# A change to a kernel

A Trainium2 kernel in raw Bass. Each change is traced through the code before it is run; then its result is given, and at the end why.

## The inputs

From the reference program:

~~~python
kernel_name = 'mk_xattn_ffn_d1_seqx_r4_b2c291'
~~~

The reference program's inputs, by name, type and shape:

~~~text
x: float32 [32, 128, 256]
ctx_1024: float32 [32, 128, 256]
itok_BxS_8_8191: int32 [32, 128]
itok_BxS2_1_8191: int32 [32, 128]
mask_BxSxS2_if1: int32 [32, 128, 128]
L0_xattn_W_q: float32 [256, 256]
L0_xattn_W_k: float32 [256, 256]
L0_xattn_W_v: float32 [256, 256]
L0_xattn_W_o: float32 [256, 256]
L0_ffn_W_exp: float32 [256, 1024]
L0_ffn_b_exp: float32 [1024]
L0_ffn_up_weights: float32 [10, 512, 2, 2]
L0_ffn_up_bias: float32 [1024]
L0_ffn_down_weights: float32 [10, 512, 2, 2]
L0_ffn_W_con: float32 [1024, 256]
L0_ffn_b_con: float32 [256]
L0_ffn_down_bias: float32 [256]
~~~

## The kernel

This version passes the check below. Parts that the changes do not touch are left out, as marked.

~~~python
from collections import namedtuple
from contextlib import ExitStack
import concourse.bass as bass
from concourse import mybir
ALU = mybir.AluOpType
ACT = mybir.ActivationFunctionType
AX_X = mybir.AxisListType.X
F32 = mybir.dt.float32
F32R = mybir.dt.float32r
BF16 = mybir.dt.bfloat16
I32 = mybir.dt.int32
P = 128
BATCHES = 32
DM = 256
KD = DM // P
HEADS, HD = 16, 16
HID = 1024
HC = HID // P
GB = 4
G = BATCHES // GB
GT = GB * P
BLOCK_STAGES = 7
MIX_STAGES = 3
PARTS = 3
HH = 8
VW = 32
EPS = 1e-5
MASKED = -(2.0 ** 100)
SCORE_ROWS = 6 * HD + 2 * PARTS
# ... lines 30 to 33 left out
FACTOR_N = HC * (2 ** (BLOCK_STAGES + 1) - 2)
# ... lines 35 to 37 left out
def build(nc, x, ctx_t, masks, pos, slopes, w_attn, w_exp_t, w_con, up_bias, out_bias,
          up_factors, down_factors, up_mix, down_mix, ones, out):
    part_scr = nc.dram_tensor("part_scr", (2, 2, PARTS, DM, GT), BF16).ap()
    pos_scr = nc.dram_tensor("pos_scr", (2, PARTS, P, GT), BF16).ap()
    max_scr = nc.dram_tensor("max_scr", (GB, PARTS * HEADS, P), BF16).ap()
    with ExitStack() as stack:
# ... lines 44 to 47 left out
        def region(name, *lives):
            tensors, size = [], 0
            for n, life in enumerate(lives):
                words = 0
                with ExitStack() as at_start:
                    for m, (shape, dt) in enumerate(life):
                        tensors.append(at_start.enter_context(nc.sbuf_tensor(f"{name}_{n}_{m}", [P, *shape], dt)))
                        count = 1
                        for d in shape:
                            count *= d
                        words += count // 2 if dt == BF16 else count
                size = max(size, words)
            sb(name, [P, size])
            return tensors
        ident = sb("ident", [P, P])
# ... lines 63 to 66 left out
        bias_sum = sb("bias_sum", [P, DM])
        mixw = [sb(f"mixw{d}", [P, MIX_STAGES, HC // 2, 4]) for d in range(2)]
# ... lines 69 to 73 left out
        w_oh = sb("w_oh", [P, KD, DM], F32R)
        w_ol = sb("w_ol", [P, KD, DM], F32R)
# ... lines 76 to 81 left out
        ah = sb("ah", [P, KD, GT], F32R)
        al = sb("al", [P, KD, GT], F32R)
        heads_t = [sb(f"heads_t{i}", [P, 512]) for i in range(2)]
        den = sb("den", [P, 2, HEADS])
        recip = sb("recip", [P, 2, HEADS])
        attn = sb("attn", [P, GB, DM])
        values_1 = sb("values1", [P, GB, HEADS, VW])
        mix_tmp = sb("mix_tmp", [P, MIX_TMP, DM + 1])
# ... lines 90 to 99 stand in the diff
        stack_ = ((HEADS, GT), BF16)
        (q_stack_0, k_stack_0, values_0, w2h, w2l, gh, gl, gf, x_res, y_out) = region(
            "attend_mem", [stack_, stack_, ((GB, HEADS, VW), F32)],
            [*[((HC, DM), F32R)] * 2, *[((2, GT), F32R)] * 2, ((2, GT), F32), *[((GB, DM), F32)] * 2])
        (q_stack_1, k_stack_1, wa, posi, posf, posr, posp, slope, outb) = region(
            "odd_stack_mem", [stack_, stack_],
            [((4, KD, DM), F32), ((2, GT), I32), ((2, GT), F32), ((2, GT), F32), ((2, PARTS, GT), BF16), ((2,), F32),
             ((2, DM), F32)])
# ... lines 108 to 110 left out
        psum = stack.enter_context(nc.psum_tensor("psum", [P, 8, 512], F32))
# ... lines 112 to 114 left out
        wc_in = sem("wc_in")
# ... lines 116 to 125 left out
        w_split = sem("w_split")
        pos_val, pos_hi, pos_rest, pos_mid, pos_split = (sem(f"pos_{n}") for n in ("val", "hi", "rest", "mid", "split"))
        pos_stored = sem("pos_stored")
        grow = sem("grow")
        pre_full = sem("pre_full")
        pre_free = sem("pre_free")
        mix_first = sem("mix_first")
        mix_out = sem("mix_out")
        made_full = sem("made_full")
        made_high = sem("made_high")
        made_free = sem("made_free")
# ... lines 137 to 139 left out
        slot_full = [sem(f"slot_full{s}") for s in range(2)]
        half_full = [sem(f"half_full{s}") for s in range(2)]
        slot_free = [sem(f"slot_free{s}") for s in range(2)]
# ... lines 143 to 151 left out
        part1_done, rest_done, part2_done, parts_done, parts_stored = (
            sem(n) for n in ("part1_done", "rest_done", "part2_done", "parts_done", "parts_stored"))
# ... lines 154 to 170 left out
        stored = sem("stored")
        Group = namedtuple("Group", "n start turn")
        FIRST_STEP, LOOP_STEP, LOOP_TURNS, LAST_STEP = -2, 1, 2, G
# ... lines 174 to 180 stand in the diff
            table, done = {}, 0
            for step in range(FIRST_STEP, LAST_STEP + 1):
                for name, stage, number in uses:
# ... lines 184 to 194 stand in the diff
            for n, g in here:
                turn_table[n, g] = (turned + (len(here) == 2 and n == "rows"), len(here))
            turned += GB * len(here)
# ... lines 198 to 208 left out
        def wait(eng, s, value):
            if not (isinstance(value, int) and value <= 0):
                eng.wait_ge(s, value)
        def wait_apart(eng, s, value):
            if isinstance(value, int):
                wait(eng, s, value)
            else:
                eng.wait_ge(s, value)
                eng.sem_inc(waits_passed, 1)
# ... lines 218 to 227 left out
        def norm_stats(g, batches):
            xg = x_all[:, bass.ds(GB * g, GB), :]
            for b in batches:
                last = nc.vector.bn_stats(stats[:, b, :], xg[:, b, :])
                if b == GB - 1:
                    last.then_inc(stats_done, 1)
        def norm_measure(dve, n):
            wait_apart(dve, stats_done, n + 1)
            for b in range(GB):
                last = nc.vector.bn_aggr(mean_var[:, b, :], stats[:, b, :])
            last.then_inc(var_done, 1)
        def norm_apply(dve, g, n, batches=range(GB)):
# ... lines 240 to 242 left out
            for b in batches:
                last = nc.vector.tensor_scalar(xn[:, b, :], xg[:, b, :], mean_var[:, b, 0:1], rstd[:, b:b + 1],
                                               ALU.subtract, ALU.mult)
                if b == GB - 1:
                    last.then_inc(xn_done, 1)
# ... lines 248 to 252 left out
        def mixes():
            for d, (bufs, plan) in ((1, ([mix_spare[:, :, 0:DM], down_a], MIX_DOWN)), (0, ([mix_spare, wet], MIX_UP))):
# ... lines 255 to 260 left out
        all_mixes = list(enumerate(mixes()))
        N_MIX = len(all_mixes) // 2
        STAGE_MIX = N_MIX // MIX_STAGES
        def mix_turn(butterfly, i):
            if butterfly == "down mixes" and i >= 2:
                return all_mixes[4 * (i - 2):4 * (i - 1)]
            if butterfly == "up mixes":
                return all_mixes[N_MIX + 3 * i:N_MIX + 3 * (i + 1)]
            return []
        def mix_source_ready(eng, n):
# ... lines 271 to 276 stand in the diff
                eng.wait_ge(mix_out, n)
        last_block = (BLOCK_STAGES - 1) % 2
        SLOT = [psum[:, 0:2, :], psum[:, 2:4, :]]
        PV, TURN = psum[:, 4, :], psum[:, 5, :]
# ... lines 281 to 291 stand in the diff
            else:
                eng.wait_ge(slot_full[s], use(s, name, g) + 1)
        def round_of(g):
            return g.start // 2 + g.turn
        with nc.Block() as block:
            @block.sync
            def _(sp):
# ... lines 299 to 304 left out
                def max_rows_in(g, b):
# ... lines 306 to 309 left out
                    sp.dma_start(q_stack[g.start % 2][SCORE_ROWS:SCORE_ROWS_M, :, b * P:(b + 1) * P],
                                 max_scr[b].rearrange("(a h) n -> a h n", a=PARTS)).then_inc(max_in[b], 16)
                def load_stacks(g, attend, half):
                    r = g.start % 2
                    if half == 0:
                        if g.start == 0:
                            sp.wait_ge(pos_stored, 32)
                        if g.start == 1:
                            sp.wait_ge(w_split, 4)
                            load_ones(1)
                        wait_apart(sp, parts_stored, 64 * (g.n + 1))
                    if attend is not None:
                        wait_apart(sp, slot_full[0], use(0, "exp", attend) + GB * (half + 1))
                    tok = HALF_TOKENS[half]
                    for side, st, pieces in ((0, q_stack[r], [(0, 0, 3), (3, 0, 2), (5, 0, 1)]),
                                             (1, k_stack[r], [(0, 0, 1), (1, 0, 1), (2, 0, 1), (3, 1, 1),
                                                              (4, 1, 1), (5, 2, 1)])):
                        scr = part_scr[r, side].rearrange("a (i h) n -> (a i) h n", h=HEADS)
# ... lines 328 to 330 left out
                        row = 6 * HD + (PARTS if side == 0 else 0)
                        sp.dma_start(st[row:row + PARTS, :, tok], pos_scr[side][:, bass.ds(HEADS * g.n, HEADS), tok])\
                            .then_inc(stack_in[r][half], 16)
# ... lines 334 to 344 stand in the diff
                        if value and b in (0, 2):
                            load_stacks(value, attend, b // 2)
# ... lines 347 to 356 stand in the diff
                        sp.dma_start(mask_raw[:].rearrange("p s b n -> p (s b) n"),
                                     masks[bass.ds(g.n, 1)].rearrange("g p s b n -> p (g s b) n"))\
                            .then_inc(mask_in, 16)
                        if g.start + 1 < G:
# ... lines 361 to 366 stand in the diff
                        for n in range(4):
                            wait_apart(sp, parts_done, 4 * g.n + n + 1)
                            side, m = n // 2, n % 2
                            sp.dma_start(part_scr[r, side, :, m * P:(m + 1) * P, :].rearrange("a p n -> p a n"),
                                         parts[:, n]).then_inc(parts_stored, 16)
# ... lines 372 to 386 left out
                for r in range(2):
                    for half in range(2):
                        sp.wait_ge(stack_in[r][half], 16 * STACK_DMAS * G // 2)
                for b in range(GB):
                    sp.wait_ge(max_in[b], 16 * G)
            @block.gpsimd
            def _(pool):
                nc.gpsimd.memset(neg_half[:, :], -0.5).then_inc(ident_ready, 1)
                nc.gpsimd.memset(ident[:, :], 0.0).then_inc(ident_ready, 1)
                pool.wait_ge(ident_ready, 2)
                nc.gpsimd.affine_select(out=ident[:, :], in_=ident[:, :], compare_op=ALU.not_equal, fill=1.0,
                                        base=0, pattern=[[-1, P]], channel_multiplier=1).then_inc(ident_ready, 1)
                pool.wait_ge(ident_ready, 3)
                nc.gpsimd.tensor_copy(ident_bf[:, :], ident[:, :]).then_inc(ident_ready, 1)
# ... lines 401 to 407 stand in the diff
                    wait_apart(pool, m_zero, n)
                    nc.gpsimd.tensor_tensor(t[:, 2], nm, t[:, 1], ALU.add).then_inc(m_safe, 1)
                    wait_apart(pool, m_safe, n)
# ... lines 411 to 418 left out
                def step(butterfly, maxima, attend, project, value):
                    for b in range(GB):
                        if maxima:
                            split_max(maxima, b)
                        if project and b == 1:
                            norm_rstd(pool, project.n)
                    if butterfly == "products":
                        norm_rstd(pool, G)
# ... lines 427 to 439 left out
            def _(act):
                def exp(g, i):
                    act.wait_ge(slot_full[0], use(0, "exp", g) + i + 1)
                    if i >= 2:
                        act.wait_ge(pv_full, 8 * g.n + i - 1)
                    nc.scalar.activation(exps[i % 2][:].rearrange("p h n -> p (h n)"),
                                         SLOT[0].rearrange("p a n -> p (a n)"), ACT.Exp).then_inc(slot_free[0], 1)
# ... lines 447 to 451 left out
                def take_values(g, c):
# ... lines 453 to 456 left out
                    if c == 1:
                        out_.then_inc(slot_free[1], 1)
# ... lines 459 to 466 left out
                def second_part(g, n):
                    s, count = ((rest_done, g.n), (slot_free[0], use(0, "query", g)),
                                *((pair_free[m], at(pair_table, "key", g)) for m in range(2)))[n]
                    act.wait_ge(s, count + 1)
                    nc.scalar.activation(parts[:, n, 1], rest[:, n % 2], ACT.Copy).then_inc(part2_done, 1)
                def take_blocks(n):
                    if n == 0:
                        act.wait_ge(mix_out, N_MIX)
                    act.wait_ge(pre_full, n + 1)
                    nc.scalar.activation(mix_spare[:, 2 * n:2 * n + 2, :], SLOT[0][:, :, 0:DM + 1], ACT.Copy)\
                        .then_inc(pre_free, 1)
                def take_product(n):
                    act.wait_ge(made_full, n + 1)
                    nc.scalar.activation(made_pieces[n][0], SLOT[1].rearrange("p a n -> p (a n)"), ACT.Copy)\
                        .then_inc(made_high, 1)
# ... lines 482 to 484 left out
                def step(butterfly, maxima, attend, project, value):
                    for i in range(2 * GB):
                        if attend:
                            exp(attend, i)
                        if maxima and i in (4, 6):
                            take_rows(maxima, i // 2 - 2)
                        for n, (src, dst, a, b, o, wfirst, wsecond) in mix_turn(butterfly, i):
                            mix_source_ready(act, n)
                            if n >= MIX_TMP:
# ... lines 494 to 505 stand in the diff
                        take_values(value, 0)
                    if project:
                        for c in range(2):
# ... lines 509 to 519 stand in the diff
                            nc.scalar.activation(ch[:, c], ctx_raw[:, c], ACT.Copy).then_inc(ctx_high, 1)
                    if attend:
                        for c in range(2):
                            act.wait_ge(pair_full[c], at(pair_table, "attn", attend) + 1)
                            nc.scalar.activation(ah[:, c, :], PAIR_BANK[c], ACT.Copy).then_inc(a_high, 1)
                    if butterfly == "down mixes":
                        take_blocks(2)
                        take_blocks(3)
                    if project:
                        wait(act, parts_stored, 64 * project.n)
# ... lines 530 to 533 left out
                        second_part(project, 3)
                pipeline(act, step)
            @block.vector
            def _(dve):
# ... lines 538 to 547 stand in the diff
                def normalise(g, b):
                    n = 4 * g.n + b + 1
                    dve.wait_ge(turn_full, turn_at("heads", g, b) + 1)
                    nc.vector.tensor_scalar(den[:, b % 2], turned[:, :, HD], 1.0, None, ALU.add)\
# ... lines 552 to 558 left out
                def make_rest(g, n):
                    dve.wait_ge(part1_done, 4 * g.n + n + 1)
                    wait(dve, parts_done, 4 * g.n + n - 1)
                    src = SLOT[0][:, n, :] if n < 2 else PAIR_BANK[n - 2]
                    nc.vector.scalar_tensor_tensor(rest[:, n % 2], src, HD ** -0.5 if n < 2 else 1.0,
                                                   parts[:, n, 0], ALU.mult, ALU.subtract)\
                        .then_inc((rest_done, slot_free[0], *pair_free)[n], 1)
                def grow_blocks(d, k):
                    done = d * (BLOCK_STAGES - 1) + k - 1
                    if k == 1:
                        dve.wait_ge(factors_in, 16 * (d + 1))
                        if d == 1:
                            dve.wait_ge(pre_full, HC // 2)
                        prev = factors[:, 0:FACTOR_AT[1]].rearrange("p (c j) -> p c j", c=HC)
                    else:
                        dve.wait_ge(grow, done)
                        prev = blocks[(k - 1) % 2].rearrange("p c j -> p (c j)")[:, 0:HC * 2 ** k]\
                            .rearrange("p (c j) -> p c j", c=HC)
                    n = 2 ** k
                    fac = factors[:, FACTOR_AT[k]:FACTOR_AT[k] + 2 * HC * n].rearrange("p (c o j) -> p c o j", c=HC, o=2)
                    dst = blocks[k % 2].rearrange("p c j -> p (c j)")[:, 0:2 * HC * n].rearrange(
                        "p (c o j) -> p c o j", c=HC, o=2)
                    nc.vector.tensor_tensor(dst, prev[:, :, None, :].to_broadcast([P, HC, 2, n]), fac, ALU.mult)\
                        .then_inc(grow, 1)
                def split_product_low(n):
                    dve.wait_ge(made_high, n + 1)
                    high, low = made_pieces[n]
                    nc.vector.tensor_tensor(low, SLOT[1].rearrange("p a n -> p (a n)"), high.bitcast(F32), ALU.subtract)\
                        .then_inc(made_free, 1)
                def split_weight(w):
                    dve.wait_ge(w_high, w + 1)
                    nc.vector.tensor_tensor(w_low_part[w][:], wa[:, w], w_high_part[w][:].bitcast(F32), ALU.subtract)\
                        .then_inc(w_split, 1)
                def split_positions():
                    dve.wait_ge(pos_in, 48)
                    for side in range(2):
                        nc.vector.tensor_scalar(posf[:, side], posi[:, side], slope[:, side:side + 1], None,
                                                ALU.mult).then_inc(pos_val, 1)
                    dve.wait_ge(pos_val, 2)
                    nc.vector.tensor_copy(posp[:, :, 0], posf[:]).then_inc(pos_hi, 1)
                    dve.wait_ge(pos_hi, 1)
                    nc.vector.tensor_tensor(posr[:], posf[:], posp[:, :, 0], ALU.subtract).then_inc(pos_rest, 1)
                    dve.wait_ge(pos_rest, 1)
                    nc.vector.tensor_copy(posp[:, :, 1], posr[:]).then_inc(pos_mid, 1)
                    dve.wait_ge(pos_mid, 1)
                    nc.vector.tensor_tensor(bias_sum[:], outb[:, 0], outb[:, 1], ALU.add).then_inc(bias_ready, 1)
                    nc.vector.tensor_tensor(posp[:, :, 2], posr[:], posp[:, :, 1], ALU.subtract).then_inc(pos_split, 1)
                def step(butterfly, maxima, attend, project, value):
# ... lines 607 to 616 stand in the diff
                            norm_stats(project.n, [i])
# ... lines 618 to 650 stand in the diff
                                                          ALU.subtract)
                            if c == 1:
                                low.then_inc(slot_free[0], 1)
# ... lines 654 to 656 left out
                            .then_inc(ctx_split[1], 1)
                    if attend:
                        for c in range(2):
# ... lines 660 to 674 stand in the diff
                            xg = x_all[:, bass.ds(GB * attend.n + 2 * c, 2), :].rearrange("p b n -> p (b n)")
                            out_ = nc.vector.tensor_tensor(xg, SLOT[1][:, c, :], xg, ALU.add)
                            if c == 1:
                                out_.then_inc(slot_free[1], 1)
                pipeline(dve, step)
            @block.tensor
            def _(pe):
                pe.wait_ge(ident_ready, 4)
                def score_half(slot, count, r, i, rows, transposed):
                    b, s = divmod(i, 2)
                    wait(pe, slot_free[slot], count)
                    keep, move = (k_stack[r], q_stack[r]) if transposed else (q_stack[r], k_stack[r])
                    tok = slice(b * P, (b + 1) * P)
                    for q in range(2):
                        dst = SLOT[slot][:, q, :]
                        nc.tensor.matmul(dst.rearrange("p (h n) -> p h n", n=P), ident_bf[:, :],
                                         mask_add[r][:, int(transposed), b:b + 1, :].to_broadcast([P, 4, P]),
                                         start=True, stop=False, skip_group_check=True)
                        for j in range(4):
                            h = s * HH + 4 * q + j
                            last = nc.tensor.matmul(dst[:, j * P:(j + 1) * P], keep[0:rows, h, tok],
                                                    move[0:rows, h, tok], start=False, stop=(j == 3),
                                                    skip_group_check=True)
                    last.then_inc(slot_full[slot], 1)
                def weigh(g, i):
                    b, s = divmod(i, 2)
                    pe.wait_ge(slot_free[0], use(0, "exp", g) + i + 1)
                    if s == 0 and b:
                        pe.wait_ge(pv_free, 4 * g.n + b)
                    for k in range(HH):
                        h = s * HH + k
                        j = k % 4
                        last = nc.tensor.matmul(PV[VW * j:VW * (j + 1), (h // 4) * P:(h // 4 + 1) * P],
                                                values[g.start % 2][:, b, h, :], exps[s][:, k, :], start=True, stop=True)
                    last.then_inc(pv_full, 1)
                def turn_heads(g, b):
                    pe.wait_ge(pv_free, 4 * g.n + b + 1)
                    wait(pe, turn_free, turn_at("heads", g, b))
                    for q in range(4):
                        last = nc.tensor.transpose(TURN[:, q * P:(q + 1) * P],
                                                   heads_t[b % 2][:, q * P:(q + 1) * P], ident[:, :])
                    last.then_inc(turn_full, 1)
                def turn_attn(g, b):
                    pe.wait_ge(turn_free, turn_at("heads", g, b) + 1)
                    for c in range(2):
                        if b == 0:
                            wait(pe, pair_free[c], at(pair_table, "attn", g))
                        last = nc.tensor.transpose(PAIR_BANK[c][:, b * P:(b + 1) * P],
                                                   attn[:, b, c * P:(c + 1) * P], ident[:, :])
                        if b == GB - 1:
                            last.then_inc(pair_full[c], 1)
# ... lines 726 to 731 left out
                def split_product(dst, pairs, first_in_bank):
                    terms = [(l, r_) for (lh, ll), (rh, rl) in pairs for l, r_ in ((lh, rh), (ll, rh), (lh, rl))]
                    for i, (l, r_) in enumerate(terms):
                        last = nc.tensor.matmul(dst, l, r_, start=(first_in_bank and i == 0),
                                                stop=(i == len(terms) - 1), skip_group_check=True)
                    return last
# ... lines 738 to 743 stand in the diff
                                             [((a_h[:, k, tok], a_l[:, k, tok]), (w_high_part[w][:, k, :], w_low_part[w][:, k, :]))
                                              for k in range(KD)], j == 0)
                    last.then_inc((half_full, slot_full)[c][1], 1)
                def projection(dst, m, w, a_h, a_l):
                    cols = slice(m * P, (m + 1) * P)
                    return split_product(dst, [((w_high_part[w][:, k, cols], w_low_part[w][:, k, cols]), (a_h[:, k, :], a_l[:, k, :]))
                                               for k in range(KD)], True)
                def turn_tokens(g):
                    pe.wait_ge(xn_done, g.n + 1)
                    wait(pe, slot_free[0], use(0, "turn_x", g))
                    for c in range(2):
                        for b in range(GB):
                            last = nc.tensor.transpose(SLOT[0][:, c, b * P:(b + 1) * P], xn[:, b, c * P:(c + 1) * P],
                                                       ident[:, :])
                        last.then_inc((half_full, slot_full)[c][0], 1)
                def exp_blocks(g, n):
                    if n == 0:
                        pe.wait_ge(wet_in, 16)
                        pe.wait_ge(grow, BLOCK_STAGES - 1)
                        pe.wait_ge(slot_free[0], use(0, "exp", g) + 2 * GB)
                    else:
                        pe.wait_ge(pre_free, n)
                    for c in range(2):
                        last = nc.tensor.matmul(SLOT[0][:, c, 0:DM + 1], blocks[last_block][:, 2 * n + c, :],
# ... lines 768 to 789 stand in the diff
                                                        down_a[:, c, :], start=(j == 0), stop=True, skip_group_check=True)
                    last.then_inc(made_full, 1)
                def step(butterfly, maxima, attend, project, value):
                    if butterfly == "up mixes":
                        pe.wait_ge(pre_free, HC // 2)
                    if maxima and maxima.start == 0:
                        pe.wait_ge(ones_in[0], 32)
                    if maxima and maxima.start == 1:
                        pe.wait_ge(ones_in[1], 32)
                    if maxima:
                        pe.wait_ge(mask_ready, maxima.n + 1)
                    for i in range(2 * GB + 3):
                        b, s = divmod(i, 2)
                        if attend and i < 2 * GB:
                            if s == 0:
                                pe.wait_ge(max_in[b], 16 * (attend.n + 1))
                            score_half(0, use(0, "exp", attend) + i, attend.start % 2, i, SCORE_ROWS_M, True)
# ... lines 807 to 813 stand in the diff
                            turn_max(maxima, b - 2)
                        if attend and s == 0 and b >= 2:
# ... lines 816 to 852 stand in the diff
        Y = [psum[:, 4 + c, :] for c in range(2)]
        with nc.Block() as block:
            @block.sync
            def _(sp):
                with sp.Fori(0, G) as g:
                    wait_apart(sp, y_done, 2 * g + 2)
                    sp.dma_start(out[bass.ds(GB * g, GB)].rearrange("b p n -> p b n"), y_out[:]).then_inc(stored, 16)
                sp.wait_ge(stored, 16 * G)
            @block.gpsimd
            def _(pool):
                def residual(g):
                    wait_apart(pool, stored, 16 * g)
                    nc.gpsimd.tensor_tensor(x_res[:], x_all[:, bass.ds(GB * g, GB), :],
                                            bias_sum[:, None, :].to_broadcast([P, GB, DM]), ALU.add)\
                        .then_inc(res_ready, 1)
                residual(0)
                with pool.Fori(1, G) as g:
                    norm_rstd(pool, g + G)
# ... lines 871 to 922 left out
            def _(pe):
                def turn_tokens(g):
                    pe.wait_ge(xn_done, g + 1 + G)
                    for c in range(2):
                        wait(pe, t_free[c], g)
                        for b in range(GB):
                            last = nc.tensor.transpose(T[c][:, b * P:(b + 1) * P], xn[:, b, c * P:(c + 1) * P],
                                                       ident[:, :])
                        last.then_inc(t_full[c], 1)
                def up(g, c):
# ... lines 933 to 936 left out
                    for k in range(KD):
                        for w, t in ((w1h, xh), (w1l, xh), (w1h, xl)):
                            last = nc.tensor.matmul(HB[c % 2], w[:, k, cols], t[:, k, :], start=(n == 0),
                                                    stop=(n == 5))
                            n += 1
                    last.then_inc(h_full, 1)
                def down(g, c):
                    pe.wait_ge(g_split, 8 * g + c + 1)
                    for b in range(GB):
                        tok = slice(b * P, (b + 1) * P)
                        for i, (t, w) in enumerate(((gh, w2h), (gl, w2h), (gh, w2l))):
                            last = nc.tensor.matmul(Y[b // 2][:, (b % 2) * DM:(b % 2 + 1) * DM], t[:, c % 2, tok],
                                                    w[:, c, :], start=(c == 0 and i == 0 and b % 2 == 0),
                                                    stop=(c == HC - 1 and i == 2), skip_group_check=True)
                    last.then_inc(ffn_used, 1)
# ... lines 952 to 1022 left out
~~~

## The check

Each version is built for the chip and then run in the instruction-level simulator with its race detector on. The run must end, and the outputs must be finite and agree with the reference within bounds. A version can fail by a data race, a semaphore race, a deadlock, NaN or inf, wrong values, a read of memory that it has not written, or a refusal by the build. The simulator fills memory that was never written with NaN and refuses most reads of bytes that still belong to an earlier tile.

## Change 1, to the kernel above

~~~diff
--- before.py
+++ after.py
@@ -90,10 +90,10 @@
         tokens = ((KD, GT), F32R)
         weight = ((KD, DM), F32R)
         (xn, xh, xl, rest, ctx_raw, parts, w_qh, w_ql, w_kh, w_kl,
-         factors, mix_spare, wet, down_a, block0, block1) = region(
+         mix_spare, factors, wet, down_a, block0, block1) = region(
             "project_mem",
             [((GB, DM), F32), tokens, tokens, ((2, GT), F32), ((KD, GT), F32), ((4, PARTS, GT), BF16), *[weight] * 4],
-            [((FACTOR_N,), F32), ((HC, DM + 1), F32), ((HC, DM + 1), F32), ((HC, DM), F32), *[((HC, P), F32)] * 2])
+            [((HC, DM + 1), F32), ((FACTOR_N,), F32), ((HC, DM + 1), F32), ((HC, DM), F32), *[((HC, P), F32)] * 2])
         blocks = [block0, block1]
         (w_vh, w_vl, ch, cl, mask_raw, w1h, w1l) = region(
             "value_mem", [weight, weight, tokens, tokens, ((2, GB, P), I32)], [((KD, HID), F32R)] * 2)
@@ -174,7 +174,7 @@
         BUTTERFLIES = {G - 2: "down mixes", G - 1: "up mixes", G: "products"}
         def stages(step):
             return [g if 0 <= g < G else None for g in (step, step - 1, step + 2, step + 1)]
-        SCORE_T = [("exp", 1, 2 * GB), ("turn_x", 2, 1), ("query", 2, 1)]
+        SCORE_T = [("exp", 1, 2 * GB), ("max", 0, 0), ("turn_x", 2, 1), ("query", 2, 1)]
         SCORE = [("max", 0, 2 * GB), ("value", 3, 1), ("output", 1, 1)]
         PAIR = [("attn", 1, 1), ("key", 2, 1)]
         def counts(uses):
@@ -184,11 +184,11 @@
                     g = stages(step)[stage]
                     if g is not None:
                         table[name, g] = done
-                        done += number
+                        done += GB if (name, g) == ("max", 0) else number
             return table
         slot_table = [counts(SCORE_T), counts(SCORE)]
         pair_table = counts(PAIR)
-        half_table = [counts(t[1:]) for t in (SCORE_T, SCORE)]
+        half_table = [counts([use for use in t if use[2] == 1]) for t in (SCORE_T, SCORE)]
         turn_table, turned = {}, 0
         for step in range(FIRST_STEP, LAST_STEP + 1):
             here = [(n, g) for n, g in zip(("rows", "heads"), stages(step)) if g is not None]
@@ -271,6 +271,7 @@
             if n == 0:
                 eng.wait_ge(small_in, 48)
                 eng.wait_ge(wc_in, 16)
+                eng.wait_ge(parts_stored, 64 * G)
             elif n == N_MIX:
                 eng.wait_ge(pre_free, HC // 2)
             elif n % STAGE_MIX == 0:
@@ -281,11 +282,13 @@
         PAIR_BANK = [psum[:, 6, :], psum[:, 7, :]]
         HALF_TOKENS = [slice(0, GT // 2), slice(GT // 2, GT)]
         flat = "p a b -> p (a b)"
-        made_pieces = [(blocks[1 - last_block].rearrange(flat), None)]
-        made_pieces += [(w1h[:, k, :], w1l[:, k, :]) for k in range(KD)]
+        made_pieces = [(w1h[:, k, :], w1l[:, k, :]) for k in range(KD)]
+        made_pieces += [(blocks[1 - last_block].rearrange(flat), None)]
         made_pieces += [tuple(w[:, c:c + HC // 2, :].rearrange(flat) for w in (w2h, w2l)) for c in (0, HC // 2)]
         def use(s, name, g):
             return at(slot_table[s], name, g)
+        def max_use(g, i):
+            return (i % 2, use(i % 2, "max", g) + i // 2) if g.start == 0 else (1, use(1, "max", g) + i)
         def bank_is_full(eng, s, name, g, c):
             if c == 0:
                 eng.wait_ge(half_full[s], at(half_table[s], name, g) + 1)
@@ -334,11 +337,14 @@
                 def step(butterfly, maxima, attend, project, value):
                     if butterfly == "down mixes":
                         sp.wait_ge(parts_stored, 64 * G)
-                        sp.dma_start(mix_spare[:, :, 0:DM], w_con).then_inc(wc_in, 16)
                         sp.dma_start(factors[:], up_factors).then_inc(factors_in, 16)
                         sp.dma_start(wet[:], w_exp_t).then_inc(wet_in, 16)
                     if project and project.start + 1 < G:
                         load_x(project.n + 1, (project.start + 1) % 2)
+                    if project and project.start == 1:
+                        sp.wait_ge(pos_split, 1)
+                        for side in range(2):
+                            sp.dma_start(pos_scr[side].rearrange("a p n -> p a n"), posp[:, side]).then_inc(pos_stored, 16)
                     for b in range(GB):
                         if maxima:
                             max_rows_in(maxima, b)
@@ -347,10 +353,6 @@
                     if butterfly == "down mixes":
                         sp.wait_ge(grow, BLOCK_STAGES - 1)
                         sp.dma_start(factors[:], down_factors).then_inc(factors_in, 16)
-                    if project and project.start == 0:
-                        sp.wait_ge(pos_split, 1)
-                        for side in range(2):
-                            sp.dma_start(pos_scr[side].rearrange("a p n -> p a n"), posp[:, side]).then_inc(pos_stored, 16)
                     if project:
                         g = project
                         wait_apart(sp, mask_ready, g.n)
@@ -361,6 +363,9 @@
                             for half in range(2):
                                 wait_apart(sp, ctx_split[half], g.n + 1)
                             load_ctx(g.n + 1)
+                        if g.start == G - 1:
+                            sp.wait_ge(slot_full[0], use(0, "query", g) + 1)
+                            sp.dma_start(mix_spare[:, :, 0:DM], w_con).then_inc(wc_in, 16)
                         r = g.start % 2
                         for half in range(2):
                             wait_apart(sp, stack_in[r][half], 16 * STACK_DMAS * round_of(g))
@@ -401,7 +406,7 @@
                 def split_max(g, b):
                     n = 4 * g.n + b + 1
                     nm, t = neg_max[:, b, :], m_tmp[:, b]
-                    wait_apart(pool, slot_free[1], use(1, "max", g) + 2 * b + 2)
+                    wait_apart(pool, slot_free[1], max_use(g, 2 * b + 1)[1] + 1)
                     nc.gpsimd.tensor_scalar(t[:, 0], nm, 2.0 ** 40, None, ALU.mult).then_inc(m_over, 1)
                     wait_apart(pool, m_over, n)
                     nc.gpsimd.tensor_scalar(t[:, 1], t[:, 0], 0.0, None, ALU.mult).then_inc(m_zero, 1)
@@ -494,12 +499,10 @@
                                 act.wait_ge(mix_out, n - MIX_TMP + 1)
                             nc.scalar.activation(mix_tmp[:, n % MIX_TMP, 0:src.shape[2]], src[:, a, :], ACT.Copy,
                                                  scale=wfirst).then_inc(mix_first, 1)
-                        if butterfly == "products" and i < 5:
-                            take_product(i)
+                        if butterfly == "products" and i in (2, 4):
+                            take_product(i // 2 + 1)
                     if maxima:
                         take_rows(maxima, 2)
-                    if butterfly == "down mixes":
-                        take_blocks(0)
                     if value:
                         if value.start < 2:
                             act.wait_ge(ones_ready, 2)
@@ -509,11 +512,18 @@
                             bank_is_full(act, 0, "turn_x", project, c)
                             nc.scalar.activation(xh[:, c, :], SLOT[0][:, c, :], ACT.Copy).then_inc(x_high, 1)
                     if butterfly == "down mixes":
-                        take_blocks(1)
+                        take_blocks(0)
+                    if butterfly == "up mixes":
+                        take_product(0)
+                        take_product(1)
+                    if butterfly == "products":
+                        take_product(4)
                     if maxima:
                         take_rows(maxima, GB - 1)
                     if value:
                         take_values(value, 1)
+                    if butterfly == "down mixes":
+                        take_blocks(1)
                     if project:
                         act.wait_ge(ctx_in, 16 * (project.n + 1))
                         for c in range(2):
@@ -538,10 +548,11 @@
                 turned = TURN.rearrange("p (h v) -> p h v", v=VW)
                 def reduce_max(g, i):
                     b, s = divmod(i, 2)
-                    dve.wait_ge(slot_full[1], use(1, "max", g) + i + 1)
+                    slot, count = max_use(g, i)
+                    dve.wait_ge(slot_full[slot], count + 1)
                     nc.vector.tensor_reduce(neg_max[:, b, s * HH:(s + 1) * HH],
-                                            SLOT[1].rearrange("p a (h n) -> p (a h) n", n=P),
-                                            AX_X, ALU.max, negate=True).then_inc(slot_free[1], 1)
+                                            SLOT[slot].rearrange("p a (h n) -> p (a h) n", n=P),
+                                            AX_X, ALU.max, negate=True).then_inc(slot_free[slot], 1)
                 def take_heads(g, b):
                     dve.wait_ge(pv_full, 8 * g.n + 2 * b + 2)
                     nc.vector.tensor_copy(heads_t[b % 2][:], PV).then_inc(pv_free, 1)
@@ -607,10 +618,10 @@
                     if project:
                         dve.wait_ge(x_in[project.start % 2], 16 * (round_of(project) + 1))
                     for i in range(2 * GB):
+                        if maxima:
+                            reduce_max(maxima, i)
                         if attend and i >= 3 and i % 2:
                             normalise(attend, (i - 3) // 2)
-                        if maxima:
-                            reduce_max(maxima, i)
                         if attend and i >= 2 and i % 2 == 0:
                             take_heads(attend, i // 2 - 1)
                         if project and i < GB:
@@ -618,33 +629,45 @@
                         if project and i == GB:
                             norm_measure(dve, project.n)
                             if project.start == 0:
-                                for w in range(4):
-                                    split_weight(w)
+                                split_weight(0)
                         if project and i >= 6:
                             norm_apply(dve, project.n, project.n, range(2 * i - 12, 2 * i - 10))
+                        if project and project.start == 1 and i == 7:
+                            split_positions()
                         for n, (src, dst, a, b, o, wfirst, wsecond) in mix_turn(butterfly, i):
                             mix_source_ready(dve, n)
                             dve.wait_ge(mix_first, n + 1)
                             nc.vector.scalar_tensor_tensor(dst[:, o, :], src[:, b, :], wsecond,
                                                            mix_tmp[:, n % MIX_TMP, 0:src.shape[2]], ALU.mult,
                                                            ALU.add).then_inc(mix_out, 1)
-                        if butterfly in ("down mixes", "up mixes"):
-                            for k in {5: (1, 2, 3), 6: (4, 5), 7: (6,)}.get(i, ()):
-                                grow_blocks(0 if butterfly == "down mixes" else 1, k)
+                        if butterfly == "down mixes":
+                            for k in {6: (1, 2, 3), 7: (4, 5)}.get(i, ()):
+                                grow_blocks(0, k)
                         if butterfly == "products" and i == 0:
                             dve.wait_ge(mix_out, 2 * N_MIX)
                             nc.vector.tensor_tensor(hid_bias[:], wet[:, :, DM], upb[:], ALU.add).then_inc(bias_ready, 1)
-                        if butterfly == "products" and 1 <= i < 5:
-                            split_product_low(i)
-                        if butterfly == "products" and i == 5:
+                        if butterfly == "products" and i == 4:
+                            split_product_low(3)
+                        if butterfly == "products" and i == 2:
                             norm_stats(0, range(GB))
                             norm_measure(dve, G)
-                        if butterfly == "products" and i == 7:
+                        if butterfly == "products" and i == 6:
                             norm_apply(dve, 0, G)
                     if attend:
                         take_heads(attend, GB - 1)
+                    if butterfly == "products":
+                        split_product_low(4)
+                    if butterfly == "down mixes":
+                        grow_blocks(0, BLOCK_STAGES - 1)
+                    if butterfly == "up mixes":
+                        split_product_low(0)
+                    if attend:
                         normalise(attend, GB - 1)
+                    if butterfly == "up mixes":
+                        split_product_low(1)
                     if project:
+                        if project.start == 0:
+                            split_weight(1)
                         for c in range(2):
                             dve.wait_ge(x_high, 2 * project.n + c + 1)
                             low = nc.vector.tensor_tensor(xl[:, c, :], SLOT[0][:, c, :], xh[:, c, :].bitcast(F32),
@@ -660,15 +683,19 @@
                             dve.wait_ge(a_high, 2 * attend.n + c + 1)
                             nc.vector.tensor_tensor(al[:, c, :], PAIR_BANK[c], ah[:, c, :].bitcast(F32),
                                                     ALU.subtract).then_inc(pair_free[c], 1)
+                    if butterfly == "up mixes":
+                        for k in range(1, BLOCK_STAGES):
+                            grow_blocks(1, k)
                     if value:
                         dve.wait_ge(mask_in, 16 * (value.n + 1))
                         nc.vector.tensor_scalar(mask_add[value.start % 2][:], mask_raw[:], 0.0, MASKED,
                                                 ALU.is_equal, ALU.mult).then_inc(mask_ready, 1)
-                    if project and project.start == 0:
-                        split_positions()
                     if project:
                         for n in range(4):
                             make_rest(project, n)
+                        if project.start == 0:
+                            split_weight(2)
+                            split_weight(3)
                     if attend:
                         for c in range(2):
                             bank_is_full(dve, 1, "output", attend, c)
@@ -738,6 +765,8 @@
                 def tokens_product(name, g, c, a_h, a_l, w):
                     if c == 0:
                         wait(pe, slot_free[1], use(1, name, g))
+                        if g.start == 0:
+                            pe.wait_ge(w_split, w + 1)
                     for j in range(2):
                         tok = slice((2 * c + j) * P, (2 * c + j + 1) * P)
                         last = split_product(SLOT[1][:, c, j * DM:(j + 1) * DM],
@@ -768,22 +797,24 @@
                                                 wet[:, 2 * n + c, :], start=True, stop=True)
                     last.then_inc(pre_full, 1)
                 def make_product(g, n):
-                    if n == 0:
+                    if n in (0, 2):
                         pe.wait_ge(slot_free[1], use(1, "output", g))
-                        pe.wait_ge(grow, 2 * (BLOCK_STAGES - 1))
-                    elif n == 1:
-                        pe.wait_ge(made_high, 1)
-                        pe.wait_ge(mix_out, 2 * N_MIX)
+                        if n == 0:
+                            pe.wait_ge(mix_out, 2 * N_MIX)
+                        else:
+                            pe.wait_ge(grow, 2 * (BLOCK_STAGES - 1))
+                    elif n == 3:
+                        pe.wait_ge(made_high, 3)
                     else:
-                        pe.wait_ge(made_free, n - 1)
+                        pe.wait_ge(made_free, n - (n > 2))
                     for q in range(2):
                         for j in range(4 if n < 3 else 2):
-                            if n == 0:
+                            if n < 2:
+                                last = nc.tensor.transpose(SLOT[1][:, q, j * P:(j + 1) * P],
+                                                           wet[:, 4 * q + j, n * P:(n + 1) * P], ident[:, :])
+                            elif n == 2:
                                 last = nc.tensor.transpose(SLOT[1][:, q, j * P:(j + 1) * P],
                                                            blocks[last_block][:, 4 * q + j, :], ident[:, :])
-                            elif n < 3:
-                                last = nc.tensor.transpose(SLOT[1][:, q, j * P:(j + 1) * P],
-                                                           wet[:, 4 * q + j, (n - 1) * P:n * P], ident[:, :])
                             else:
                                 c = 4 * (n - 3) + 2 * q + j
                                 last = nc.tensor.matmul(SLOT[1][:, q, j * DM:(j + 1) * DM], blocks[1 - last_block][:, c, :],
@@ -807,7 +838,7 @@
                         if maxima and i < 2 * GB:
                             if i % GB == 0:
                                 pe.wait_ge(stack_in[maxima.start % 2][i // GB], 16 * STACK_DMAS * (round_of(maxima) + 1))
-                            score_half(1, use(1, "max", maxima) + i, maxima.start % 2, i, SCORE_ROWS, False)
+                            score_half(*max_use(maxima, i), maxima.start % 2, i, SCORE_ROWS, False)
                         if attend and s == 1 and b >= 1:
                             turn_heads(attend, b - 1)
                         if maxima and s == 0 and b >= 2:
@@ -816,37 +847,46 @@
                             turn_attn(attend, b - 2)
                         if attend and 1 <= i <= 2 * GB:
                             weigh(attend, i - 1)
-                        if butterfly == "products" and i < 5:
-                            make_product(attend, i)
-                        if butterfly == "down mixes" and i >= 2 * GB:
-                            exp_blocks(attend, i - 2 * GB)
+                        if butterfly == "products" and i in (2, 4, 8):
+                            make_product(attend, {2: 2, 4: 3, 8: 4}[i])
+                        if butterfly == "up mixes" and i >= 2 * GB:
+                            if i < 2 * GB + 2:
+                                make_product(attend, i - 2 * GB)
+                        if butterfly == "down mixes" and i > 2 * GB:
+                            exp_blocks(attend, i - 2 * GB - 1)
                         if value and i == 2 * GB:
                             tokens_product("value", value, 0, ch, cl, 2)
                         if project and i == 2 * GB + 1:
                             turn_tokens(project)
                         if value and i == 2 * GB + 1:
                             tokens_product("value", value, 1, ch, cl, 2)
-                    if project and project.start == 0:
-                        pe.wait_ge(w_split, 4)
                     if project:
                         pe.wait_ge(slot_free[0], use(0, "query", project))
+                        if project.start == 0:
+                            pe.wait_ge(w_split, 1)
                         for m in range(2):
                             projection(SLOT[0][:, m, :], m, 0, xh, xl).then_inc((half_full, slot_full)[m][0], 1)
                     if project:
                         for c in range(2):
                             pe.wait_ge(ctx_split[c], project.n + 1)
+                        if project.start == 0:
+                            pe.wait_ge(w_split, 2)
                         for m in range(2):
                             wait(pe, pair_free[m], at(pair_table, "key", project))
                             projection(PAIR_BANK[m], m, 1, ch, cl).then_inc(pair_full[m], 1)
                     if butterfly == "down mixes":
-                        exp_blocks(attend, 3)
+                        exp_blocks(attend, 2)
                     if attend:
+                        if butterfly == "up mixes":
+                            pe.wait_ge(made_free, 2)
                         if butterfly == "products":
                             pe.wait_ge(made_free, 4)
                         for c in range(2):
                             pe.wait_ge(pair_free[c], at(pair_table, "attn", attend) + 1)
                         for c in range(2):
                             tokens_product("output", attend, c, ah, al, 3)
+                    if butterfly == "down mixes":
+                        exp_blocks(attend, 3)
                 pipeline(pe, step)
         T = [psum[:, c, :] for c in range(2)]
         HB = [psum[:, 2 + i, :] for i in range(2)]
~~~

### Trace

1. The hunks in order.
 - (a) project_mem, second life: `mix_spare` now comes before `factors`.
 - (b) SCORE_T gains `("max", 0, 0)`; `counts` adds GB for ("max", 0); `half_table` filters on number 1.
 - (c) `mix_source_ready` at n == 0 adds `parts_stored >= 64*G`.
 - (d) `made_pieces` is reordered: w1 pieces 0 and 1, block piece 2, w2 pieces 3 and 4. `max_use` is new.
 - (e) sp: the pos_scr store moves to project 1, and the w_con load moves into project G-1 after `slot_full[0]` query.
 - (f) pool: `split_max` waits on `max_use(g, 2b+1)`.
 - (g) act: `take_product` and `take_blocks` move.
 - (h) dve: `reduce_max` uses a slot; grows, splits and `split_weight` move.
 - (i) pe: `w_split` waits, `make_product` and `exp_blocks` move.

2. Steps and stages. `stages(step)` gives maxima=step, attend=step-1, project=step+2, value=step+1. "down mixes" is step G-2=6: maxima 6, attend 5, project None (8), value 7. "up mixes" is step 7: maxima 7, attend 6. "products" is step 8: attend 7. Project 7 is step 5.

3. Counts in (b). `counts(SCORE)` also contains ("max", 0, 2*GB), and its max 0 now adds 4. In SCORE_T max 0 adds 4 and the others 0. At step 0, `max_use` gives slot 0 for even i and slot 1 for odd i, 4 each, so the totals match.
 Does the slot 0 order hold at step 0? Attend is None there, max 0 comes first, then turn_x 2, then query 2. In the code `turn_tokens` is at i=9, after scores i=0..7. The table order is exp, max, turn_x, query: it matches.
 `at()` is left out; it maps start and n to a table with affine behaviour across the loop. Loop steps run from LOOP_STEP=1, two turns. The max 0 irregularity lies at step 0, ahead of the loop, so later entries shift by a constant. Loop-period increments are unchanged: SCORE_T per step 8+0+1+1, SCORE 8+1+1.

4. half_table. SCORE_T leaves turn_x and query; SCORE leaves value and output. In the old form t[1:] gave the same names. But `done += GB if (name, g) == ("max", 0)` cannot fire there, since max is filtered out. It closes.

5. `split_max` for start 0 waits on `slot_free[1] >= max_use(g,2b+1)[1]+1`. With g=0: i=2b+1, slot 1, use+b, so use+b+1. Is the slot 0 half, i=2b, ordered too? DVE reduces i=2b before i=2b+1, and the Trainium skill calls the VectorE queue strict FIFO, though it also warns that a DVE write is not visible to a same-engine reader without a semaphore. Here the reader is pool, waiting on the later instruction's completion. For other groups the old wait use+2b+2 equals use+(2b+1)+1 and had the same shape: it covers both halves by the count, and count 2b+2 requires both increments. For group 0, the i=2b increment goes to `slot_free[0]`, which pool does not wait on. Completion of the later instruction on one in-order engine is relied on elsewhere in this kernel: `last.then_inc(var_done, 1)` covers four bn_aggr writes by the last, and `norm_stats` likewise. It closes.

6. Slot 0 wait by PE. `score_half` waits `slot_free[slot] >= count`, count = use(0,max)+i//2. At step 0 the preceding slot 0 uses are turn_x and query of projects 0 and 1 (steps -2, -1), 2 each, so use=4; freed counts come from xl (c==1) and `make_rest` n=1: 2 per project. It matches.
 `turn_tokens` for project 2 waits use(turn_x)=8: four reduces on slot 0. DVE order at step 0 puts `reduce_max` before xl. No cycle.

7. Pos store at project 1 (step -1). `load_stacks` for value 0 is step -1, b=0 and 2, and waits `pos_stored >= 32`. In (e) the store precedes the b loop in the same step, so sp waits `pos_split` first.
 DVE emits `split_positions` at step -1, i==7, after norm_apply, needing `pos_in` 48 (an earlier load in left-out lines). Before it on DVE at step -1: x_in[1], loaded by sp at step -2 with `load_x(project.n+1, ...)` under project 0. norm_apply needs `rstd` from pool and nothing from sp at step -1. At step -2 the DVE tail needs `x_high`, ctx, PE query and key, and `split_weight(1..3)`; `w_high` comes from act.
 sp at step -2 waits `mask_ready` >= 0 and later `parts_done` 1..4, all made at step -2. No cycle. `bias_sum` write and `outb` move along with it.

8. posp aliasing. posi..outb share odd_stack_mem with q_stack_1/k_stack_1. Stack 1 is first written at value 1 (step 0). `load_stacks` g.start==1 waits `w_split >= 4` and then `load_ones(1)`. Are the posp reads by the sp DMA done by then? Group 0's load waits `pos_stored >= 32` at step -1 on sp, earlier in the same program. `outb` read: bias_ready add comes before the pos_split add on DVE. `wa` reads end at `w_split` 4. It closes.
 Does `w_split` 4 exist at that time? `split_weight(2)`, `(3)` are at the end of step -2 on DVE: yes.

9. `w_split` waits on PE. Query waits 1, key 2, value 0 waits w+1=3 (step -1), output 0 waits 4 at step 1. Does a deadlock arise at step -2? DVE: `split_weight(0)` at i==4, `(1)` before xl; PE query waits w_split 1 and x split, key waits 2; `make_rest` follows. No cycle. Values 2 and 3 come after `make_rest` on DVE. The wait `w_split >= w+1` sits in `tokens_product` for c==0, g.start==0, in both value and output: fine.

10. w_con. `mix_spare` now sits at project_mem offset 0, HC*(DM+1)=2056 words, covering xn (GB*DM=1024 words) and the first 1032 words of xh (KD*GT=1024), plus 8 words into xl.
 - xn ends at 1024, xh 1024..2048, xl 2048..3072. So `mix_spare` reaches xl[0:8] in its 257-wide layout. The DMA writes `mix_spare[:,:,0:DM]`: last row c=7 starts at 1799, writes 1799..2055; word 2055 is excluded (256 elements, 1799..2054). This touches xl words 2048..2054.
 - The DMA waits `slot_full[0] >= use(0,"query",g)+1`, raised by the last query matmul m=1. Query reads xh and xl, all of them before that increment, since matmuls complete in order. xn is read by `turn_tokens` earlier on PE. DVE reads of xh for xl precede PE's wait on the split. Writers xh (act), xl (DVE) are before it as well. The DMA is safe against data readers. xn write by norm_apply for project 7 is earlier.
 - Is the order visible to a race detector? PE's query waited on slot_free[0] from DVE's xl, hence on act. It closes.

11. mix readers at n==0: act/dve wait `small_in`, `wc_in`, and `parts_stored >= 64*G`. MIX_DOWN buffers are mix_spare and down_a. down_a offset: 2056+FACTOR_N(8*254=2032)+2056=6144, ending 8192. The first life: xn 0..1024, xh..2048, xl..3072, rest ..4096, ctx_raw ..5120, parts (4*3*512 bf16=3072 words) 5120..8192. So down_a overlaps parts, closed by the new parts_stored wait. factors (2056..4088) and wet (4088..6144) are loaded after sp's `parts_stored` wait: xl, rest and ctx_raw are finished by then. w_qh..w_kl start at 8192 (4*512) to 10240; block0, block1 at 8192..10240. Block writes by DVE grow over w_q/w_k: factors_in comes after parts_stored, itself after PE key. It closes.

12. Step 6 on act: mix_turn starts at i=2; `wc_in` is already issued at step 5. `take_blocks(0)` waits `mix_out >= N_MIX`, `pre_full >= 1`. PE `exp_blocks(0)` is at i=9: waits `grow >= 6`, and use(0,exp,attend)+8. DVE's `grow_blocks(0,6)` now follows take_heads(attend,3), which needs pv_full of weigh i=7 issued at PE i=8. No cycle. sp: waits `grow` 6 then loads down_factors.
 `exp_blocks(1)` at i=10, waits pre_free 1 from `take_blocks(0)`. Act before `take_blocks(0)`: `take_rows(maxima,2)`, `take_values(value,0)`. `take_rows(2)` requires turn_max(b=2) at PE i=8: earlier. Value c=0 product is issued at i=8 and waits slot_free[1] from reduce_max 7: fine. PE at i=9 issues `exp_blocks(0)` ahead of value c=1.
 `turn_max(maxima, 3)` at i=10 precedes exp_blocks(1). Act `take_rows(3)`, `take_values(1)`, `take_blocks(1)` follow. Then PE `exp_blocks(2)` waits pre_free 2, act takes it after ah. exp_blocks(2) on PE precedes output; act `ah` needs PE turn_attn at i ≤ 10: done. `exp_blocks(3)` after the output: act `take_blocks(2)`, then `(3)`. Fine.
 take_blocks(0) writes `mix_spare` words 0..514, after mix_out N_MIX, when the down mixes finished.

13. DVE step 6 tail: grow(6), normalise(3), then al for attend, mask_add, output. At step 7: up mixes need `pre_free >= 4`; grow_blocks(1,k) waits factors_in 32, after output? It precedes output on DVE. sp's down_factors load was issued at step 6. PE waits for nothing from grow(1) before output at step 7: it waits `made_free >= 2`. Blocks are read by exp_blocks, `pre_full` 4. Fine.

14. `make_product(0)` at step 7, i=8: waits slot_free[1] use(1,output,6) and `mix_out >= 2*N_MIX`. Up mixes: mix_turn gives 3 per i, i=0..7, 24 against N_MIX=12*... The count of up mixes must be N_MIX, as before. Act and DVE finish all by i=7. Slot 1: at step 7, uses are max 7 (8), no value, output 6. use(output) follows max, freed by reduce_max 7. Product 0 increments made_full, not slot_full. `take_product(0)` after take_rows(2): DVE `split_product_low(0)` made_free 1. Product 1 waits made_free `1-(False)`=1, at i=9. PE i=10 turn_max(3) and turn_attn follow.
 DVE between low(0) and low(1) has normalise(3), which needs turn_heads(3) on PE at i=9, b=4: issued before make_product at i=9. Good. Act: both take_products precede take_rows(3); product 1 precedes i=10. Fine.
 w1h/w1l live in value_mem over w_vh..cl. Words: w1h KD*HID=2048, first life w_vh 512, w_vl 512, ch 1024, cl 1024, mask_raw 1024; w1l is 2048..4096, covering cl and mask_raw. Last value 7 is step 6; mask_raw 7 is read by DVE mask_add at step 6. w1h written by act at step 7 after made_full, PE after value 7 matmuls. w1l is written by DVE at step 7, after its own mask_add; cl read by PE ended. Closed: PE's wait for `mask_ready` 8 at step 7 reaches DVE through `made_full` and `made_high`.

15. Step 8: `make_product(2)` at i=2 waits slot_free[1] use(1,output,7) and grow 12. use(output,7) counts output 6's free, DVE at the end of step 7. made_pieces[2] is the block, low None. Act takes it at i=2 with n=2, made_full 3; writing blocks[1-last_block]. Product 3 at i=4 waits made_high 3, act take(3) at i=4, DVE low(3) at i==4: made_high 4, made_free 3. Product 4 at i=8 waits made_free 4-1=3. act take(4) later, low(4) after take_heads; output waits made_free 4. Totals: 0,1,3,4 = 4.
 The w2 pieces live in attend_mem: w2h, w2l over q_stack_0. Region words: each stack 16*512/2=4096; w2h 2048 and w2l 2048 lie inside q_stack_0. At step 8 attend 7 uses stack 1 (odd). q_stack_0's last reader is attend 6's scores at step 7. Product 3 act write: PE finished. values_0 is beyond 8192. Fine.
 norm_stats(0) at i==2 reads x_all group 0, done long ago; norm_apply at i==6 writes xn at words 0..1024, overlapping `mix_spare`!

16. Suspicion: xn against mix_spare in step 8. Formerly words 0..2032 were factors, dead by then. Who reads mix_spare at step 8? The up mixes read mix_spare/wet and finish, counted by mix_out 2*N_MIX, which DVE waits at i==0 of products. Act reads for mixes are each followed by mix_first, consumed by DVE. The final up result is in wet (`wet[:, :, DM]`, products read wet). So mix_spare is dead; closed by `dve.wait_ge(mix_out, 2 * N_MIX)`. The phase-two writers of xh and xl are in left-out lines; those are unchanged except that mix_spare/factors swap. Phase-two `xh` spans 1024..2048 and xl 2048..3072, over mix_spare and factors, both dead.

17. PSUM for step 0: slot 0 is shared by reduce_max and score_half, guarded by slot_full[0]. sp `load_stacks` waits `slot_full[0]` only with attend. Act `bank_is_full(act,0,"turn_x",...)` c=1 waits slot_full use+1, with max counted. `half_full[0]` is unaffected. Act at step 0 has no exp.

18. At step 5, sp waits slot_full query inside project G-1, after the mask load. PE query needs x only, and ctx is already loaded. The loop covers steps 1..4 (LOOP_TURNS 2 of 2 steps), so step 5 is unrolled and `g.start == G-1` is a Python test; `use(0,"query",g)` is an integer.

19. Weighing. Every moved access meets a wait: the riskiest, the w_con DMA over xn/xh/xl, closes by `sp.wait_ge(slot_full[0], use(0, "query", g) + 1)`, and down_a over parts by the added `parts_stored`. The least certain point is group 0's max half on `slot_free[0]`, which pool reads through a later DVE completion, the same reliance as `last.then_inc` elsewhere. The residual doubt is `at()` around the step 0 shift. The forecast is that the check is passed.

Verdict before the run: it passes the check (chance of passing: 77 in 100).

### Result

The version passed the check.

## Why change 1 passed

A near version failed with a data race:

~~~text
RaceCondition: Single-core race (core 0)
WRITE(project_mem_1_3) without proper synchronization with prior op READ(project_mem_0_5) that updates parts_stored to 480, but this WRITE only waited on parts_stored >= 448. The prior op is SDMA packets on HWDGE queue of SP (qSPDynamicHW) engines 0,1,2,3,4,5,6,7,8,9,10,11,12,13,14,15 (#272 on engine 0).
Prior Instruction I-553 :  SP DMACopy wait:S[parts_done]>=30 out=[dt.bfloat16@part_scr_set+851968:[[512, 128], [131072, 3], [1, 512]]] in=[dt.bfloat16@project_mem_0_5_set+1536:[[6144, 128], [512, 3], [1, 512]]] queue=qSPDynamicHW mode=Copy oob_is_err=True cce_op=AluOpType.bypass single_packet=False ant_dge_precooked=True  update:S[parts_stored]+=16
[cut]
~~~

From that version to this one:

~~~diff
--- before.py
+++ after.py
@@ -272,4 +272,5 @@
                 eng.wait_ge(small_in, 48)
                 eng.wait_ge(wc_in, 16)
+                eng.wait_ge(parts_stored, 64 * G)
             elif n == N_MIX:
                 eng.wait_ge(pre_free, HC // 2)
~~~

The likeliest break was the early `w_con` load. Before the change it followed `sp.wait_ge(parts_stored, 64 * G)`, so `wc_in` implied that the part stores had landed. It now follows only the query's `slot_full[0]` and is issued before project 7's stores, so `wc_in` no longer says anything about them.

The down mixes use `mix_spare` and `down_a`. Recounted, `down_a` takes words 6144..8191 of project_mem, inside `parts` at 5120..8191. The added `eng.wait_ge(parts_stored, 64 * G)` asks for 512 before the first mix.

The near version lacks only that line. In its message project_mem_1_3 is `down_a` and project_mem_0_5 is `parts`; `parts_done` >= 30 is 4·7+1+1, the store of piece 1 of group 7, reaching 16·30 = 480. The writer had seen only 448 = 64·7, the value of `wait(act, parts_stored, 64 * project.n)` for group 7. The writer is not named; likely it is the vector engine's mix, inheriting Act's wait through `mix_first`.

The rule is the message's: an engine's write over the source of an SP DMA needs a wait that covers the DMA's completion. The Trainium skill's DMA page agrees that only the full semaphore count shows a DMA finished.

On a chip. No chip run of this version is shown, and a pass in the simulator leaves that open.

The trace in hindsight. The forecast was right. Step 11 decided it: `down_a` over `parts`, "closed by the new parts_stored wait". One slip: step 10 says "the first 1032 words of xh", but xh has 1024, so 1024 of xh and 8 of xl are covered. It does not change the verdict. Step 14 leaves "N_MIX=12*..." unfinished and assumes the count, since `mixes` is cut; both mix schedules do have room for 24 mixes (six turns of 4, eight of 3). Steps 3 and 18 rest on the unprinted `at` and `pipeline`. The pass settles, for the simulator, the step 0 count shift and step 5's doubt about group 0's first half on `slot_free[0]`.

To carry over. When a load is moved ahead of a wait, list every engine that relied on that load's semaphore to inherit the wait, and check that each still waits for the DMA reads of memory it will overwrite.
